# A change to a kernel

A Trainium2 kernel in Tile for eight cores. Each change is traced through the code before it is run; then its result is given, and at the end why.

## The inputs

From the reference program:

~~~python
kernel_name = 'mk_cond_seq_d2_seqx_r4_d7d582'
~~~

The reference program's inputs, by name, type and shape, before any split over the cores:

~~~text
x: bfloat16 [2, 1024, 256]
cond_1024: bfloat16 [2, 256]
L0_cond_W_mod: bfloat16 [256, 1536]
L0_cond_b_mod: bfloat16 [1536]
L0_cond_W_qkv: bfloat16 [256, 3072]
L0_cond_W_out: bfloat16 [1024, 256]
L0_cond_b_out: bfloat16 [256]
L0_cond_W1: bfloat16 [256, 1024]
L0_cond_b1: bfloat16 [1024]
L0_cond_W2: bfloat16 [1024, 256]
L0_cond_b2: bfloat16 [256]
L1_cond_norm_g: bfloat16 [256]
L1_cond_norm_b: bfloat16 [256]
L1_cond_Wq: bfloat16 [256, 256]
L1_cond_bq: bfloat16 [256]
L1_cond_Wk: bfloat16 [256, 256]
L1_cond_bk: bfloat16 [256]
L1_cond_Wv: bfloat16 [256, 256]
L1_cond_bv: bfloat16 [256]
L1_cond_emb_W: bfloat16 [256, 512]
L1_cond_emb_b: bfloat16 [512]
L1_cond_sn_g: bfloat16 [256]
L1_cond_sn_b: bfloat16 [256]
L1_cond_out_W: bfloat16 [256, 256]
L1_cond_out_b: bfloat16 [256]
~~~

## The kernel

This version passes the check below. Parts that the changes do not touch are left out, as marked.

~~~python
from contextlib import ExitStack
from concourse import bass, mybir
from concourse.libnrt import get_dma_mask_from_physical, logical_to_physical_core_id
from concourse.masks import make_identity
BF = mybir.dt.bfloat16
F32 = mybir.dt.float32
ALU = mybir.AluOpType
ACTF = mybir.ActivationFunctionType
AX = mybir.AxisListType
ET = mybir.EngineType
GROUP = [list(range(8))]
EPS = 1e-5
SET_LN_EXP, SET_GELU, SET_SILU = 6, 10, 18
SUM_LO, SUM_HI = 1e-22, 1e22
def input_shard_spec():
    return {"x": ("core_a", None, None), "cond_1024": ("core_a", None)}
def kernel(tc, ins, outs):
    nc = tc.nc
    with ExitStack() as ctx:
        const = ctx.enter_context(tc.sbuf_pool(name="const", bufs=1))
        wk = ctx.enter_context(tc.sbuf_pool(name="wk", bufs=2))
        ctx.enter_context(tc.manual_schedule())
        P = lambda shape, dt, name: const.tile(shape, dt, name=name)
        dma = nc.sync.dma_start
        def load_table(i):
            nc.scalar.add_instruction(mybir.InstLoadActFuncSet(
                name=nc.get_next_instruction_name(), engine=ET.Activation, act_func_set_id=i))
        RB = P([128, 3072], BF, "RB")
        cown = P([128, 256], BF, "cown")
        nc.gpsimd.memset(cown[:], 0.0)
        nc.gpsimd.dma_start(out=cown[0:1, :], in_=ins["cond_1024"][:, :])
        ident = P([128, 128], BF, "ident")
        make_identity(nc, ident[:])
        bm = P([128, 8], F32, "bm")
        nc.gpsimd.memset(bm[:], 1.0)
        nc.gpsimd.affine_select(out=bm[:], in_=bm[:], compare_op=ALU.is_ge, fill=0.0, base=0,
                                pattern=[[-16, 8]], channel_multiplier=1)
        nc.gpsimd.affine_select(out=bm[:], in_=bm[:], compare_op=ALU.is_ge, fill=0.0, base=15,
                                pattern=[[16, 8]], channel_multiplier=-1)
        nc.gpsimd.memset(RB[:], 0.0)
        xt = P([128, 2, 4, 256], BF, "xt")
        xv = ins["x"][0, :, :].rearrange("(g h p) f -> p h g f", p=128, h=2)
# ... lines 43 to 64 left out
        def load_bc(key, src):
            bcr[key] = P([128, 256], BF, "bc_" + key)
            dma(out=bcr[key][:], in_=src.to_broadcast([128, 256]))
# ... lines 68 to 104 left out
        def f_par():
            nc.vector.tensor_reduce(out=par[:], in_=bm[:].rearrange("p (a i) -> p i a", i=2), axis=AX.X, op=ALU.add)
        vv = P([128, 2, 8, 33], BF, "vv")
        nc.gpsimd.memset(vv[:, :, :, 32:33], 1.0)
        ots = [P([128, 8, 128], BF, f"ot{i}") for i in range(4)]
        for t in ots:
            nc.gpsimd.memset(t[:], 0.0)
        ga = [P([128, 8, 256], BF, f"ga{h}") for h in range(2)]
        b4_dve = (nc.vector.partition_id() // 4) * 4
        attn = ExitStack()
        ps = attn.enter_context(tc.psum_pool(name="ps", bufs=2))
        S_ = lambda shape=[128, 1024], dt=F32: ps.tile(shape, dt, name="s", tag="s", bufs=2)
        O_ = lambda: ps.tile([128, 2, 512], F32, name="o", tag="o", bufs=1)
        M_ = lambda shape=[128, 512], dt=F32: ps.tile(shape, dt, name="m", tag="m", bufs=2)
        mm = nc.tensor.matmul
        wu = S_()[:, 0:512]
        def warm(n):
            for _ in range(n):
                mm(wu, lhsT=zero[:, 0:128], rhs=zero[:], start=True, stop=True)
# ... lines 124 to 127 left out
        def colmm(out, r, off, first):
            mm(out, lhsT=r[:, off:off + 128], rhs=ones128[:, 0:1], start=first, stop=True, skip_group_check=True)
# ... lines 130 to 134 left out
        def stats(h, gs):
            st = wk.tile([128, 4, 6], F32, name="st")
            for g in gs:
                nc.vector.bn_stats(out=st[:, g, :], in_=xt[:, h, g, :])
            for g in gs:
                nc.vector.bn_aggr(out=mv[:, h, g, :], in_=st[:, g, :])
        def rstd(h):
            nc.scalar.activation(out=rs[:, h, :], in_=mv[:, h, :, 1], func=ACTF.Ln, bias=epsc[:])
            nc.scalar.activation(out=rs[:, h, :], in_=rs[:, h, :], func=ACTF.Exp, scale=-0.5)
        stats(0, [2, 3])
        stats(0, [0, 1])
# ... lines 146 to 149 left out
        se = wk.tile([128, 2], F32, name="se")
        sc_own = P([128, 2], BF, "sc_own")
        rstd(0)
        stats(1, [0])
        nc.vector.tensor_scalar(out=se[:], in0=pc, scalar1=-1.0, scalar2=80.0, op0=ALU.mult, op1=ALU.min)
        nc.scalar.activation(out=se[:], in_=se[:], func=ACTF.Exp)
        warm(4)
        def neg_mr(h):
            nc.vector.scalar_tensor_tensor(out=nmr[:, h, :], in0=mv[:, h, :, 0], scalar=-1.0, in1=rs[:, h, :],
                                           op0=ALU.mult, op1=ALU.mult)
        def norm_dve(h, g):
            nc.vector.tensor_scalar(out=xn[:, h, g, :], in0=xt[:, h, g, :], scalar1=mv[:, h, g, 0:1],
                                    scalar2=rs[:, h, g:g + 1], op0=ALU.subtract, op1=ALU.mult)
        def norm_act(h, g):
            nc.scalar.activation(out=xn[:, h, g, :], in_=xt[:, h, g, :], func=ACTF.Identity,
                                 scale=rs[:, h, g:g + 1], bias=nmr[:, h, g:g + 1])
        scB = P([128, 2, 128], BF, "scB")
        neg_mr(0)
# ... lines 168 to 172 left out
        norm_dve(0, 2)
        nc.vector.tensor_tensor(out=sc_own[:], in0=pc, in1=se[:], op=ALU.mult)
        stats(1, [1])
        pm = pct[:, 1, 0:4]
# ... lines 177 to 185 left out
        def transp(h, c, t):
            for g in range(4):
                nc.tensor.transpose(t[:, g * 128:(g + 1) * 128], xn[:, h, g, c * 128:(c + 1) * 128], ident[:])
        def modulate(h, c, t, eng):
            o = xnT[:, c, h * 512:(h + 1) * 512]
            if eng == "d":
                nc.vector.tensor_scalar(out=o, in0=t[:, 0:512], scalar1=modc[:, 2 + c:3 + c], scalar2=modc[:, c:c + 1],
                                        op0=ALU.mult, op1=ALU.add)
            else:
                nc.scalar.activation(out=o, in_=t[:, 0:512], func=ACTF.Identity, scale=modc[:, 2 + c:3 + c],
                                     bias=modc[:, c:c + 1])
        tE = [M_([128, 512], BF), M_([128, 512], BF)]
        for c in range(2):
            transp(0, c, tE[c])
        stats(1, [2])
        def modpart(c, lo, hi, eng):
            o = xnT[:, c, lo:hi]
            if eng == "d":
                nc.vector.tensor_scalar(out=o, in0=tE[c][:, lo:hi], scalar1=modc[:, 2 + c:3 + c],
                                        scalar2=modc[:, c:c + 1], op0=ALU.mult, op1=ALU.add)
            else:
                nc.scalar.activation(out=o, in_=tE[c][:, lo:hi], func=ACTF.Identity, scale=modc[:, 2 + c:3 + c],
                                     bias=modc[:, c:c + 1])
        modpart(0, 0, 512, "d")
        modpart(1, 0, 512, "a")
        stats(1, [3])
        ve = wk.tile([128, 4], F32, name="ve4")
        nc.vector.tensor_scalar(out=ve[:], in0=mv[:, 1, :, 1], scalar1=EPS, scalar2=None, op0=ALU.add)
        nc.gpsimd.tensor_tensor(out=rs[:, 1, :], in0=ve[:], in1=mhalf[:, 0:1].to_broadcast([128, 4]), op=ALU.pow)
        QT = [P([128, 1024], BF, f"QT{p}") for p in range(2)]
        KT = [P([128, 1024], BF, f"KT{p}") for p in range(2)]
        V = P([128, 8, 4, 65], BF, "V")
        nc.gpsimd.memset(V[:, :, :, 64:65], 1.0)
        steps = {}
        def qk(p, s, h, eng="d", part=None):
            key = ("qk", p, s, h)
            if part != 1:
                steps[key] = M_()
            t = steps[key]
            for c in range(2) if part is None else (part,):
# ... lines 226 to 229 left out
            dst = (QT if s == 0 else KT)[p][:, h * 512:(h + 1) * 512]
            if eng == "a":
                nc.scalar.copy(out=dst, in_=t[:])
            else:
                nc.vector.tensor_copy(out=dst, in_=t[:])
        def vtile(t2, part=None):
            if part != 1:
                steps[t2] = M_()
            t = steps[t2]
            for i in range(2) if part is None else (part,):
                for c in range(2):
                    mm(t[:, i * 256:(i + 1) * 256], lhsT=xnT[:, c, (t2 * 2 + i) * 128:(t2 * 2 + i + 1) * 128],
                       rhs=wqkv[:, 2, c, :], start=(c == 0), stop=(c == 1))
            if part == 0:
                return
            nc.vector.tensor_copy(out=V[:, t2 * 2:t2 * 2 + 2, :, 0:64],
                                  in_=t[:].rearrange("p (a h d) -> p a h d", a=2, h=4))
# ... lines 247 to 252 left out
        NU = len(units)
# ... lines 254 to 256 left out
        def emit_s(u):
            h, p, kt = units[u]
            s = S_()
            for e in range(2):
                r = slice(e * 64, (e + 1) * 64)
                mm(s[:, e * 512:(e + 1) * 512], lhsT=KT[p][r, kt * 128:(kt + 1) * 128],
                   rhs=QT[p][r, h * 512:(h + 1) * 512], start=True, stop=True)
            st_s[u] = s
        def emit_exp(u):
            pe = wk.tile([128, 1024], BF, name="pexp", bufs=5)
            nc.scalar.activation(out=pe[:], in_=st_s.pop(u)[:], func=ACTF.Exp, scale=0.125)
            st_p[u] = pe
        def emit_pv(u):
            h, p, kt = units[u]
            if kt == 0:
                acc[(h, p)] = O_()
            o = acc[(h, p)][:, :, 0:260].rearrange("q e (c d) -> q e c d", c=4)
            for e in range(2):
                for c in range(4):
                    mm(o[:, e, c, :], lhsT=st_p[u][:, e * 512 + c * 128:e * 512 + (c + 1) * 128],
                       rhs=V[:, kt, p * 2 + e, :], start=(kt == 0 and c == 0), stop=(kt == 7), skip_group_check=True)
        rall = P([128, 4, 2, 4], F32, "rall")
        def emit_norm(hp):
            o = acc.pop(hp)[:, :, 0:260].rearrange("q e (c d) -> q e c d", c=4)
            r = rall[:, hp[0] * 2 + hp[1], :, :]
            nc.vector.reciprocal(out=r, in_=o[:, :, :, 64])
            on = wk.tile([128, 4, 2, 64], BF, name="on")
            nc.vector.tensor_tensor(out=on[:].rearrange("q c e d -> q e c d"), in0=o[:, :, :, 0:64],
                                    in1=r.unsqueeze(3).to_broadcast([128, 2, 4, 64]), op=ALU.mult)
            return on
        def emit_send(hp, on, dve=(), guard=None):
            t = M_([128, 4, 128], BF)
            for c in range(4):
                nc.tensor.transpose(t[:, c, :], on[:, c, :, :].rearrange("q e d -> q (e d)"), ident[:])
# ... lines 291 to 304 left out
        def f_odd_tr():
            ts = [M_([128, 512], BF) for _ in range(2)]
            for c in range(2):
                transp(1, c, ts[c])
            for c in range(2):
                modulate(1, c, ts[c], "d")
        cols = P([128, 24], F32, "cols")
        colA = P([128, 2], F32, "colA")
        colB = P([128, 2], F32, "colB")
        scm = P([128, 2], F32, "scm")
        colt = {}
        def f_cols0(t):
            for j in range(4):
                colmm(t[:, j:j + 1], bmod, 768 + j * 128, j == 0)
                for c in range(2):
                    mm(t[:, j:j + 1], lhsT=wmod2[:, c, 256 + j * 128:384 + j * 128], rhs=sc_own[:, c:c + 1],
                       start=False, stop=True, skip_group_check=True)
        def f_cols0_ev(t):
            nc.vector.tensor_copy(out=cols[:, 8:10], in_=t[:, 0:2])
            nc.vector.tensor_scalar(out=scm[:], in0=t[:, 2:4], scalar1=1.0, scalar2=None, op0=ALU.add)
        def f_cols1(t):
            first = True
            for i, nm in enumerate(("L1_cond_norm_g", "L1_cond_norm_b", "L1_cond_sn_g", "L1_cond_sn_b")):
                for c in range(2):
                    colmm(t[:, i * 2 + c:i * 2 + c + 1], rows[nm], c * 128, first)
                    first = False
            for j in range(4):
                colmm(t[:, 8 + j:9 + j], rows["L1_cond_emb_b"], j * 128, False)
                for c in range(2):
                    mm(t[:, 8 + j:9 + j], lhsT=embw[:, c, j * 128:j * 128 + 128], rhs=sc_own[:, c:c + 1],
                       start=False, stop=True, skip_group_check=True)
        def f_cols1_ev(t):
            nc.vector.tensor_copy(out=cols[:, 0:8], in_=t[:, 0:8])
            nc.vector.tensor_copy(out=cols[:, 12:16], in_=t[:, 8:12])
            s1p = wk.tile([128, 2], F32, name="s1p")
            nc.vector.tensor_scalar(out=s1p[:], in0=cols[:, 12:14], scalar1=1.0, scalar2=None, op0=ALU.add)
            nc.vector.tensor_tensor(out=colA[:], in0=s1p[:], in1=cols[:, 4:6], op=ALU.mult)
            nc.vector.tensor_tensor(out=colB[:], in0=s1p[:], in1=cols[:, 6:8], op=ALU.mult)
            nc.vector.tensor_tensor(out=colB[:], in0=colB[:], in1=cols[:, 14:16], op=ALU.add)
        brows = {k: v[:] for k, v in bcr.items()}
        gmr = P([128, 2, 256], BF, "gmrows")
        def f_scB():
            nc.vector.tensor_copy(out=scB[:], in_=sc_own[:].unsqueeze(2).to_broadcast([128, 2, 128]))
        def f_brow(i):
            off, k = ((0, "gmsa"), (768, "gmlp"))[i]
            t = M_([128, 256])
            for c in range(2):
                mm(t[:], lhsT=scB[:, c, :], rhs=wmod2[:, c, off:off + 256], start=(c == 0), stop=(c == 1))
            nc.vector.tensor_tensor(out=gmr[:, i, :], in0=t[:], in1=brows["b_" + k], op=ALU.add)
            brows[k] = gmr[:, i, :]
        def f_memga():
            for t in ga:
                nc.gpsimd.memset(t[:], 0.0)
        woutb = P([128, 8, 256], BF, "woutb")
        w2b = P([128, 8, 256], BF, "w2b")
# ... lines 360 to 363 left out
        def f_fold_wout(q):
            sl = slice(q * 4, q * 4 + 4)
            nc.vector.tensor_tensor(out=woutb[:, sl, :], in0=wout[:, sl, :],
                                    in1=brows["gmsa"].unsqueeze(1).to_broadcast([128, 4, 256]), op=ALU.mult)
        def f_fold_w2(q):
            sl = slice(q * 4, q * 4 + 4)
            nc.vector.tensor_tensor(out=w2b[:, sl, :], in0=w2[:, sl, :],
                                    in1=brows["gmlp"].unsqueeze(1).to_broadcast([128, 4, 256]), op=ALU.mult)
        def f_resA():
            tmp = wk.tile([128, 256], F32, name="gbo")
            nc.gpsimd.tensor_tensor(out=tmp[:], in0=brows["gmsa"], in1=brows["b_out"], op=ALU.mult)
            nc.gpsimd.tensor_tensor(out=res0[:], in0=xown[:], in1=tmp[:].unsqueeze(1).to_broadcast([128, 2, 256]),
                                    op=ALU.add)
        def f_resB():
            nc.gpsimd.tensor_tensor(out=gb2[:], in0=brows["gmlp"], in1=brows["b2"], op=ALU.mult)
            nc.gpsimd.tensor_tensor(out=gob[:], in0=brows["gate"], in1=brows["out_b"], op=ALU.mult)
        def f_fold_ow():
            nc.gpsimd.tensor_tensor(out=owb[:], in0=lw["out_W"][:],
                                    in1=brows["gate"].unsqueeze(1).to_broadcast([128, 2, 256]), op=ALU.mult)
        x1 = P([128, 2, 256], F32, "x1")
        x2 = P([128, 2, 256], F32, "x2")
        res1 = P([128, 2, 256], F32, "res1")
        res2 = P([128, 2, 256], F32, "res2")
        hT = P([128, 2, 2, 128], BF, "hT")
        gT = P([128, 2, 8, 128], BF, "gT")
        lnv = {}
        def outproj(h, t, ps_=(0, 1)):
            for p in ps_:
                for g in range(4):
                    mm(t[:, 0:256], lhsT=OTr[(h, p)][:, bass.ds(b4_pe + g, 1), :].rearrange("p a j -> p (a j)"),
                       rhs=woutb[:, g * 2 + p, :], start=(p == 0 and g == 0), stop=(p == 1 and g == 3))
        def ln_stats(key, srcs, eng="a", mid=lambda: None):
            n = len(srcs)
            st = wk.tile([128, n, 6], F32, name="lst", bufs=4)
            if key not in lnv:
                lnv[key] = P([128, n, 2], F32, "lmv" + key), P([128, n], F32, "lrs" + key)
            m, r = lnv[key]
            for i, src in enumerate(srcs):
                nc.vector.bn_stats(out=st[:, i, :], in_=src)
            mid()
            for i in range(n):
                nc.vector.bn_aggr(out=m[:, i, :], in_=st[:, i, :])
            if eng == "p":
                ve = wk.tile([128, n], F32, name="lve", bufs=4)
                nc.vector.tensor_scalar(out=ve[:], in0=m[:, :, 1], scalar1=EPS, scalar2=None, op0=ALU.add)
                nc.gpsimd.tensor_tensor(out=r[:], in0=ve[:], in1=mhalf[:, 0:n], op=ALU.pow)
        def ln_rstd(key):
            m, r = lnv[key]
            nc.scalar.activation(out=r[:], in_=m[:, :, 1], func=ACTF.Ln, bias=epsc[:])
            nc.scalar.activation(out=r[:], in_=r[:], func=ACTF.Exp, scale=-0.5)
        def ln_apply(key, src, i=0):
            m, r = lnv[key]
            o = wk.tile([128, 256], BF, name="lno", bufs=4)
            nc.vector.tensor_scalar(out=o[:], in0=src, scalar1=m[:, i, 0:1], scalar2=r[:, i:i + 1], op0=ALU.subtract,
                                    op1=ALU.mult)
            return o
        def transpose2(o, t):
            for c in range(2):
                nc.tensor.transpose(t[:, c, :], o[:, c * 128:(c + 1) * 128], ident[:])
        def evac2(dst, t, sc, sh):
            for c in range(2):
                nc.vector.tensor_scalar(out=dst[:, c, :], in0=t[:, c, :], scalar1=sc[:, c:c + 1],
                                        scalar2=sh[:, c:c + 1], op0=ALU.mult, op1=ALU.add)
        def ff1_bias(t, half):
            for i in range(4):
                k = half * 4 + i
                mm(t[:, i * 128:(i + 1) * 128], lhsT=rows["L0_cond_b1"][:, k * 128:(k + 1) * 128], rhs=ones128[:],
                   start=(i == 0), stop=False, skip_group_check=True)
        def ff1(t, half, h, cs=(0, 1)):
            for i in range(4):
                k = half * 4 + i
                for c in cs:
                    mm(t[:, i * 128:(i + 1) * 128], lhsT=w1[:, c, k * 128:(k + 1) * 128], rhs=hT[:, h, c, :],
                       start=False, stop=(c == 1), skip_group_check=True)
        fl = P([128, 1], F32, "fl")
# ... lines 439 to 441 left out
        def g_local():
            c = wk.tile([128, 32], F32, name="gc")
            ra = rall[:].rearrange("q i e c -> q (i e c)")
            nc.vector.tensor_scalar(out=c[:], in0=ra, scalar1=1.0 / SUM_HI, scalar2=1.0 / SUM_LO, op0=ALU.max, op1=ALU.min)
            nc.vector.tensor_tensor(out=c[:], in0=c[:], in1=ra, op=ALU.is_equal)
            nc.vector.tensor_reduce(out=fl[:], in_=c[:], axis=AX.X, op=ALU.add)
        gct = P([128, 1], BF, "gct")
        def g_red():
            nc.vector.tensor_reduce(out=gct[:], in_=fg[:, :, 0], axis=AX.X, op=ALU.min)
        def g_flag(t):
            mm(t, lhsT=ones128[:], rhs=gct[:], start=True, stop=True)
        def g_int(t):
            nc.vector.tensor_scalar(out=slowi[:], in0=t, scalar1=32.0 * 128 - 0.5, scalar2=None, op0=ALU.is_lt)
        def g_load():
            gt["rv"] = nc.values_load(slowi[0:1, 0:1], engines=(ET.PE, ET.Activation, ET.DVE, ET.Pool, ET.SP), min_val=0,
                                      max_val=1, skip_runtime_bounds_check_because="written as 0 or 1 by a comparison")
        t0 = {}
        def f_t0_op(p):
            if p == 0:
                t0["po"] = M_([128, 256])
            outproj(0, t0["po"], (p,))
            if p == 1:
                nc.vector.tensor_tensor(out=x1[:, 0, :], in0=t0["po"][:], in1=res0[:, 0, :], op=ALU.add)
                ln_stats("l2_0", [x1[:, 0, :]], "p")
        def f_t0_apply():
            t0["o"] = ln_apply("l2_0", x1[:, 0, :])
        fill = {u: [] for u in range(NU + 1)}
        post = {u: [] for u in range(NU + 1)}
# ... lines 470 to 515 left out
        load_table(SET_GELU)
        colt0 = S_()
        pf0 = S_()
        def warma(n, t):
            for _ in range(n):
                mm(t[:, 0:512], lhsT=zero[:, 0:128], rhs=zero[:], start=True, stop=True)
        f_cols0(colt0)
        warma(1, pf0)
        t0t = ps.tile([128, 2, 128], BF, name="o", tag="o", bufs=1)
        emit_send(*pend, dve=[f_t0_apply], guard=lambda: (f_cols0_ev(colt0), g_local()))
        transpose2(t0["o"], t0t)
        for c in range(2):
            nc.scalar.activation(out=hT[:, 0, c, :], in_=t0t[:, c, :], func=ACTF.Identity, scale=scm[:, c:c + 1],
                                 bias=cols[:, 8 + c:9 + c])
        colt = M_()
        f_cols1(colt)
        f_cols1_ev(colt)
# ... lines 533 to 535 left out
        for half in range(2):
            ff1(pf0[:, half * 512:(half + 1) * 512], half, 0)
        nc.scalar.activation(out=gT[:, 0, :, :].rearrange("p a b -> p (a b)"), in_=pf0[:], func=ACTF.Gelu)
        nc.gpsimd.tensor_tensor(out=res1[:, 0, :], in0=x1[:, 0, :], in1=gb2[:], op=ALU.add)
        f_fold_ow()
        def ff2(h, t, ks=range(8)):
            for k in ks:
                mm(t[:], lhsT=gT[:, h, k, :], rhs=w2b[:, k, :], start=(k == 0), stop=(k == 7))
        xT2 = P([128, 2, 2, 128], BF, "xT2")
        ek = P([128, 2, 256], BF, "ek")
        qn = P([128, 2, 256], BF, "qn")
        qT = P([128, 2, 2, 128], BF, "qT")
        cx = P([128, 2, 2, 18], F32, "cx")
        gx = P([128, 8, 2, 36], F32, "gx")
        def l3_tr(h, t=None):
            o = ln_apply(f"l3_{h}", x2[:, h, :])
            t = t or T_([128, 2, 128], BF)
            transpose2(o, t)
            return t
        def l3_ev(h, t):
            evac2(xT2[:, h, :, :], t, cols[:, 0:2], cols[:, 2:4])
        def k_mm(h):
            pk = T_([128, 2, 128])
            for o in range(2):
                for c in range(2):
                    mm(pk[:, o, :], lhsT=lw["Wk"][:, c, o * 128:(o + 1) * 128], rhs=xT2[:, h, c, :],
                       start=(c == 0), stop=(c == 1))
            return pk
        def k_max(h, pk):
            nm = wk.tile([128, 2], BF, name="nm")
            nc.vector.tensor_reduce(out=nm[:], in_=pk[:], axis=AX.X, op=ALU.max, negate=True)
            dg = wk.tile([128, 2, 128], BF, name="dg")
            nc.vector.tensor_tensor(out=dg[:], in0=ident[:].unsqueeze(1).to_broadcast([128, 2, 128]),
                                    in1=nm[:].unsqueeze(2).to_broadcast([128, 2, 128]), op=ALU.mult)
            nc.vector.tensor_copy(out=cx[:, h, :, 17], in_=nm[:])
            return dg
        def kv_mm(h):
            pkt, pvt = T_([128, 256]), T_([128, 256])
            for c in range(2):
                mm(pkt[:], lhsT=xT2[:, h, c, :], rhs=lw["Wk"][:, c, :], start=(c == 0), stop=False,
                   skip_group_check=True)
            for c in range(2):
                mm(pvt[:], lhsT=xT2[:, h, c, :], rhs=lw["Wv"][:, c, :], start=(c == 0), stop=(c == 1))
            return pkt, pvt
        def k_shift(pkt, dg):
            for o in range(2):
                mm(pkt[:, o * 128:(o + 1) * 128], lhsT=ones128[:], rhs=dg[:, o, :], start=False, stop=(o == 1),
                   skip_group_check=True)
        def v_copy(h, t):
            nc.scalar.copy(out=vv[:, h, :, 0:32], in_=t[:].rearrange("p (a n) -> p a n", a=8))
        def ctx_mm(h):
            t = T_([128, 2, 33])
            for o in range(2):
                for j in range(4):
                    mm(t[j * 32:(j + 1) * 32, o, :], lhsT=ek[:, h, o * 128 + j * 32:o * 128 + (j + 1) * 32],
                       rhs=vv[:, h, o * 4 + j, :], start=(o == 0), stop=True, skip_group_check=True)
            return t
        def ctx_pack(h, t):
            tmp = wk.tile([128, 2, 16], F32, name="cxm")
            nc.vector.tensor_scalar(out=tmp[:], in0=t[:, :, 16:32], scalar1=par[:, 1:2], scalar2=None, op0=ALU.mult)
            nc.vector.tensor_copy(out=cx[:, h, :, 16:17], in_=t[:, :, 32:33])
            nc.vector.scalar_tensor_tensor(out=cx[:, h, :, 0:16], in0=t[:, :, 0:16], scalar=par[:, 0:1], in1=tmp[:],
                                           op0=ALU.mult, op1=ALU.add)
        def ctx_send(h):
            with tc.collective(replica_groups=GROUP, shared_outs=[gx[:, :, h, :]], sems=1) as cc:
                inc = cc.remote_dma_broadcast_einops(gx[:, :, h, :], cx[:, h, :, :].rearrange("p o n -> p (o n)"),
                                                     remote_sem=cc.sems[0], repeat="R p f -> S p R f")
                cc.wait_inc(cc.sems[0], inc, acquire=[gx[:, :, h, :]])
        def q_mm(h):
            t = T_([128, 256])
            mm(t[:], lhsT=ones128[:], rhs=rows["L1_cond_bq"], start=True, stop=False)
            for c in range(2):
                mm(t[:], lhsT=xT2[:, h, c, :], rhs=lw["Wq"][:, c, :], start=False, stop=(c == 1))
            return t
        bc16 = lambda t: t[:].unsqueeze(2).to_broadcast([128, 16, 16])
        def q_sub(t):
            qm = wk.tile([128, 16], F32, name="qm")
            qs = wk.tile([128, 256], F32, name="qs")
            v3 = t[:].rearrange("p (h d) -> p h d", h=16)
            nc.vector.tensor_reduce(out=qm[:], in_=v3, axis=AX.X, op=ALU.max)
            nc.vector.tensor_tensor(out=qs[:].rearrange("p (h d) -> p h d", h=16), in0=v3, in1=bc16(qm), op=ALU.subtract)
            return qs
        def q_fin(h, qs):
            qd = wk.tile([128, 16], F32, name="qd")
            s3 = qs[:].rearrange("p (h d) -> p h d", h=16)
            nc.vector.tensor_reduce(out=qd[:], in_=s3, axis=AX.X, op=ALU.add)
            nc.vector.reciprocal(out=qd[:], in_=qd[:])
            nc.vector.tensor_tensor(out=qn[:, h, :].rearrange("p (h d) -> p h d", h=16), in0=s3, in1=bc16(qd), op=ALU.mult)
        def q_tr(h):
            t = T_([128, 2, 128], BF)
            transpose2(qn[:, h, :], t)
            nc.vector.tensor_copy(out=qT[:, h, :, :], in_=t[:])
        def safe_attention():
            load_table(SET_LN_EXP)
            res = P([128, 2, 8, 128], BF, "slow")
            with tc.For_i(0, 8, 1) as hp:
                tq = M_([128, 2, 128])
                for h in range(2):
                    for c in range(2):
                        mm(tq[:, h, :], lhsT=wall[:, c, bass.ds(hp * 128, 128)],
                           rhs=xnT[:, c, bass.ds(gidx_pe * 128 + h * 512, 128)], start=(c == 0), stop=(c == 1))
                q2 = wk.tile([128, 2, 128], BF, name="q2", bufs=1)
                nc.vector.tensor_copy(out=q2[:], in_=tq[:])
                k2 = wk.tile([128, 1024], BF, name="k2", bufs=1)
                v2 = wk.tile([128, 8, 128], BF, name="v2", bufs=1)
                for n in range(2):
                    tk = S_()[:, 0:512]
                    for c in range(2):
                        mm(tk, lhsT=wall[:, c, bass.ds(hp * 128 + 1024, 128)],
                           rhs=xnT[:, c, n * 512:(n + 1) * 512], start=(c == 0), stop=(c == 1))
                    nc.vector.tensor_copy(out=k2[:, n * 512:(n + 1) * 512], in_=tk)
                    tv = S_()[:, 0:512].rearrange("q (a b) -> q a b", a=4)
                    for i in range(4):
                        for c in range(2):
                            mm(tv[:, i, :], lhsT=xnT[:, c, (n * 4 + i) * 128:(n * 4 + i + 1) * 128],
                               rhs=wall[:, c, bass.ds(hp * 128 + 2048, 128)], start=(c == 0), stop=(c == 1))
                    nc.vector.tensor_copy(out=v2[:, n * 4:n * 4 + 4, :], in_=tv)
                with tc.For_i(0, 2, 1) as h:
                    q3 = wk.tile([128, 128], BF, name="q3", bufs=1)
                    nc.vector.tensor_copy(out=q3[:], in_=q2[:, bass.ds(h, 1), :].rearrange("q a b -> q (a b)"))
                    on2 = wk.tile([128, 128], BF, name="on2", bufs=1)
                    for e in range(2):
                        r = slice(e * 64, (e + 1) * 64)
                        nm = wk.tile([128, 6], F32, name="snm")
                        s_ = S_()
                        s2 = [s_[:, n * 512:(n + 1) * 512] for n in range(2)]
                        for n in range(2):
                            mm(s2[n], lhsT=q3[r, :],
                               rhs=k2[r, n * 512:(n + 1) * 512], start=True, stop=True)
                            nc.vector.tensor_reduce(out=nm[:, n:n + 1], in_=s2[n], axis=AX.X, op=ALU.max)
                        nc.vector.tensor_scalar(out=nm[:, 2:3], in0=nm[:, 0:1], scalar1=nm[:, 1:2], scalar2=-0.125,
                                                op0=ALU.max, op1=ALU.mult)
                        pr = wk.tile([128, 1024], BF, name="pexp", bufs=5)
                        for n in range(2):
                            nc.scalar.activation(out=pr[:, n * 512:(n + 1) * 512], in_=s2[n], func=ACTF.Exp, scale=0.125,
                                                 bias=nm[:, 2:3], accum_out=nm[:, 3 + n:4 + n])
                        tt = M_([128, 8, 128], BF)
                        for n in range(8):
                            nc.tensor.transpose(tt[:, n, :], pr[:, n * 128:(n + 1) * 128], ident[:])
                        pT = wk.tile([128, 8, 128], BF, name="pT2", bufs=1)
                        nc.vector.tensor_copy(out=pT[:], in_=tt[:])
                        to = M_([128, 64])
                        for n in range(8):
                            mm(to[:], lhsT=pT[:, n, :], rhs=v2[:, n, r], start=(n == 0), stop=(n == 7))
                        nc.vector.tensor_tensor(out=nm[:, 5:6], in0=nm[:, 3:4], in1=nm[:, 4:5], op=ALU.add)
                        nc.vector.reciprocal(out=nm[:, 5:6], in_=nm[:, 5:6])
                        nc.vector.tensor_scalar(out=on2[:, r], in0=to[:], scalar1=nm[:, 5:6], scalar2=None, op0=ALU.mult)
                    to = M_([128, 128], BF)
                    nc.tensor.transpose(to[:], on2[:], ident[:])
                    nc.vector.tensor_copy(out=res[:, bass.ds(h, 1), bass.ds(hp, 1), :].rearrange("q a b c -> q (a b c)"),
                                          in_=to[:])
            with tc.For_i(0, 2, 1) as h:
                one = lambda t: t[:, bass.ds(h, 1), :].rearrange("q a b -> q (a b)")
                po = M_([128, 256])
                for k in range(8):
                    mm(po[:], lhsT=res[:, bass.ds(h, 1), k, :].rearrange("q a b -> q (a b)"), rhs=woutb[:, k, :],
                       start=(k == 0), stop=(k == 7))
                nc.vector.tensor_tensor(out=one(x1), in0=po[:], in1=one(res0), op=ALU.add)
                nc.gpsimd.tensor_tensor(out=one(res1), in0=one(x1), in1=gb2[:], op=ALU.add)
                ln_stats("s2", [one(x1)], "p")
                o = ln_apply("s2", one(x1))
                t = M_([128, 2, 128], BF)
                transpose2(o, t)
                for c in range(2):
                    nc.vector.tensor_scalar(out=hT[:, bass.ds(h, 1), c, :].rearrange("q a b -> q (a b)"), in0=t[:, c, :],
                                            scalar1=scm[:, c:c + 1], scalar2=cols[:, 8 + c:9 + c], op0=ALU.mult, op1=ALU.add)
            load_table(SET_GELU)
            with tc.For_i(0, 8, 1) as k:
                t = M_([128, 2, 128])
                mm(t[:], lhsT=rows["L0_cond_b1"][:, bass.ds(k * 128, 128)], rhs=ones128[:].unsqueeze(1).to_broadcast([128, 2, 128]),
                   start=True, stop=False)
                for c in range(2):
                    mm(t[:], lhsT=w1[:, c, bass.ds(k * 128, 128)], rhs=hT[:, :, c, :], start=False, stop=(c == 1))
                nc.scalar.activation(out=gT[:, :, bass.ds(k, 1), :].rearrange("q h a b -> q h (a b)"), in_=t[:], func=ACTF.Gelu)
            t = M_([128, 256])
            ff2(0, t)
            nc.vector.tensor_tensor(out=x2[:, 0, :], in0=t[:], in1=res1[:, 0, :], op=ALU.add)
            ln_stats("l2_1", [x1[:, 1, :]], "p")
        po1 = S_()[:, 0:256]
        pfo = O_()
        pf = [pfo[:, half, :] for half in range(2)]
        outproj(1, po1, (0,))
        for _ in range(2):
            mm(pf[0], lhsT=zero[:, 0:128], rhs=zero[:], start=True, stop=True)
        outproj(1, po1, (1,))
        py0, tfl = M_([128, 256]), M_([128, 1])
        ff2(0, py0)
        nc.vector.tensor_tensor(out=x1[:, 1, :], in0=po1, in1=res0[:, 1, :], op=ALU.add)
        ln_stats("l2_1", [x1[:, 1, :]], "p", mid=g_red)
        g_flag(tfl[:])
        g_int(tfl[:])
        for half in range(2):
            ff1_bias(pf[half], half)
        nc.vector.tensor_tensor(out=x2[:, 0, :], in0=py0[:], in1=res1[:, 0, :], op=ALU.add)
        g_load()
        with tc.If(gt["rv"] > 0, preferred_fallthrough_block=False):
            safe_attention()
        t21, t30 = M_([128, 2, 128], BF), M_([128, 2, 128], BF)
        o = ln_apply("l2_1", x1[:, 1, :])
        wt = S_()
        def warm3(n):
            for _ in range(n):
                mm(wt[:, 0:512], lhsT=zero[:, 0:128], rhs=zero[:], start=True, stop=True)
        warm3(4)
        transpose2(o, t21)
        warm3(1)
        def ev_h1():
            evac2(hT[:, 1, :, :], t21, scm, cols[:, 8:10])
        ln_stats("l3_0", [x2[:, 0, :]], "p", mid=ev_h1)
        nc.gpsimd.tensor_tensor(out=res1[:, 1, :], in0=x1[:, 1, :], in1=gb2[:], op=ALU.add)
        nc.gpsimd.tensor_tensor(out=res2[:, 0, :], in0=x2[:, 0, :], in1=gob[:], op=ALU.add)
        for c in range(2):
            for half in range(2):
                ff1(pf[half], half, 1, (c,))
        for half in range(2):
            nc.scalar.activation(out=gT[:, 1, half * 4:half * 4 + 4, :].rearrange("p a b -> p (a b)"), in_=pf[half],
                                 func=ACTF.Gelu)
        l3_tr(0, t30)
        l3_ev(0, t30)
        attn.close()
        tp = ctx.enter_context(tc.psum_pool(name="tp", bufs=1, reuse_waits="tile"))
        T_ = lambda shape=[128, 512], dt=F32: tp.tile(shape, dt, name="t", tag="t", bufs=7)
        wt = tp.tile([128, 512], F32, name="wt", tag="wt", bufs=1)
        def warm2(n):
            for _ in range(n):
                mm(wt[:], lhsT=zero[:, 0:128], rhs=zero[:], start=True, stop=True)
        load_table(SET_LN_EXP)
        py1 = T_([128, 256])
        ff2(1, py1)
        nc.vector.tensor_tensor(out=x2[:, 1, :], in0=py1[:], in1=res1[:, 1, :], op=ALU.add)
        ln_stats("l3_1", [x2[:, 1, :]])
        ln_rstd("l3_1")
        nc.gpsimd.tensor_tensor(out=res2[:, 1, :], in0=x2[:, 1, :], in1=gob[:], op=ALU.add)
        pk0 = k_mm(0)
        pkt0, pvt0 = kv_mm(0)
        pq0 = q_mm(0)
        dg0 = k_max(0, pk0)
        k_shift(pkt0, dg0)
        t31 = l3_tr(1)
        v_copy(0, pvt0)
        nc.scalar.activation(out=ek[:, 0, :], in_=pkt0[:], func=ACTF.Exp)
        l3_ev(1, t31)
        cp0 = ctx_mm(0)
        qs0 = q_sub(pq0)
        pk1 = k_mm(1)
        pkt1, pvt1 = kv_mm(1)
        dg1 = k_max(1, pk1)
        v_copy(1, pvt1)
        k_shift(pkt1, dg1)
        nc.scalar.activation(out=ek[:, 1, :], in_=pkt1[:], func=ACTF.Exp)
        nc.scalar.activation(out=qs0[:], in_=qs0[:], func=ACTF.Exp)
        ctx_pack(0, cp0)
        ctx_send(0)
        pq1 = q_mm(1)
        cp1 = ctx_mm(1)
        ctx_pack(1, cp1)
        ctx_send(1)
        qs1 = q_sub(pq1)
        nc.scalar.activation(out=qs1[:], in_=qs1[:], func=ACTF.Exp)
        q_fin(0, qs0)
        q_fin(1, qs1)
        q_tr(0)
        q_tr(1)
        pyy = [T_([128, 256]) for _ in range(2)]
        for h in range(2):
            mm(pyy[h][:], lhsT=ones128[:], rhs=rows["L1_cond_bv"], start=True, stop=False, skip_group_check=True)
        g8 = gx[:, bass.ds(b4_dve, 4), :, :].rearrange("p r t (o n) -> p (r t) o n", o=2)
        gm = wk.tile([128, 2], F32, name="gm")
        nc.vector.tensor_reduce(out=gm[:], in_=g8[:, :, :, 17].rearrange("p r o -> p o r"), axis=AX.X, op=ALU.min)
        wr = wk.tile([128, 8, 2], F32, name="wr")
        nc.vector.tensor_tensor(out=wr[:], in0=gm[:].unsqueeze(1).to_broadcast([128, 8, 2]), in1=g8[:, :, :, 17],
                                op=ALU.subtract)
        nc.scalar.activation(out=wr[:], in_=wr[:], func=ACTF.Exp)
        load_table(SET_SILU)
        wx = wk.tile([128, 2, 17, 8], F32, name="wx")
        nc.vector.tensor_tensor(out=wx[:].rearrange("p o n r -> p r o n"), in0=g8[:, :, :, 0:17],
                                in1=wr[:].unsqueeze(3).to_broadcast([128, 8, 2, 17]), op=ALU.mult)
        cs = wk.tile([128, 2, 17], F32, name="cs")
        nc.vector.tensor_reduce(out=cs[:], in_=wx[:], axis=AX.X, op=ALU.add)
        rc = wk.tile([128, 2], F32, name="rc")
        nc.vector.reciprocal(out=rc[:], in_=cs[:, :, 16])
        BD = P([128, 2, 8, 16], BF, "BD")
        for o in range(2):
            nc.vector.scalar_tensor_tensor(out=BD[:, o, :, :], in0=cs[:, o, 0:16].unsqueeze(1).to_broadcast([128, 8, 16]),
                                           scalar=rc[:, o:o + 1], in1=bm[:].unsqueeze(2).to_broadcast([128, 8, 16]),
                                           op0=ALU.mult, op1=ALU.mult)
        for h in range(2):
            for o in range(2):
                mm(pyy[h][:, o * 128:(o + 1) * 128], lhsT=qT[:, h, o, :], rhs=BD[:, o, :, :].rearrange("p h l -> p (h l)"),
                   start=False, stop=(o == 1), skip_group_check=True)
        tY = [T_([128, 2, 128], BF) for _ in range(2)]
        ln_stats("l4", [pyy[0][:], pyy[1][:]], "p")
        m4, r4 = lnv["l4"]
        nm4 = wk.tile([128, 1], F32, name="nm4")
        nc.vector.scalar_tensor_tensor(out=nm4[:], in0=m4[:, 1, 0:1], scalar=-1.0, in1=r4[:, 1:2], op0=ALU.mult, op1=ALU.mult)
        for h in range(2):
            if h == 0:
                o = ln_apply("l4", pyy[h][:], h)
            else:
                o = wk.tile([128, 256], BF, name="lno", bufs=4)
                nc.scalar.activation(out=o[:], in_=pyy[h][:], func=ACTF.Identity, scale=r4[:, 1:2], bias=nm4[:])
            for c in range(2):
                nc.tensor.transpose(tY[h][:, c, :], o[:, c * 128:(c + 1) * 128], ident[:])
        sT = P([128, 2, 2, 128], BF, "sT")
        for h in range(2):
            for c in range(2):
                nc.scalar.activation(out=sT[:, c, h, :], in_=tY[h][:, c, :], func=ACTF.Silu, scale=colA[:, c:c + 1],
                                     bias=colB[:, c:c + 1])
        og = P([128, 2, 256], BF, "og")
        outv = outs[0][:, :, :].rearrange("b (g h p) f -> h p (b g) f", p=128, h=2)
        pz = [T_([128, 256]) for _ in range(2)]
        for h in range(2):
            for c in range(2):
                mm(pz[h][:], lhsT=sT[:, c, h, :], rhs=owb[:, c, :], start=(c == 0), stop=(c == 1))
            nc.vector.tensor_tensor(out=og[:, h, :], in0=pz[h][:], in1=res2[:, h, :], op=ALU.add)
        with tc.collective(replica_groups=GROUP, shared_outs=[ga[0][:], ga[1][:]], sems=2) as cc:
            for arm in tc.SwitchCoreId([ET.Pool], n=128):
                me = arm.logical % 8
                base = arm.logical - me
                dst = logical_to_physical_core_id(base)
                src = logical_to_physical_core_id(arm.logical)
                mask = get_dma_mask_from_physical(src, dst)
                for h in range(2):
                    cc.remote_dma(ga[h][:, me, :], og[:, h, :], remote_sem=cc.sems[h], pid=dst % 8,
# ... lines 860 to 868 left out
~~~

## The check

Each version is built for the chip and then run in the instruction-level simulator with its race detector on. The run must end, and the outputs must be finite and agree with the reference within bounds. A version can fail by a data race, a semaphore race, a deadlock, NaN or inf, wrong values, a read of memory that it has not written, or a refusal by the build. The simulator fills memory that was never written with NaN and refuses most reads of bytes that still belong to an earlier tile. Tile gives a tile its slot at its first write; tiles of one tag take their slots in the order in which the code first writes them, while other ready work may be reordered; a deadlock over slots is found when the kernel is built.

## Change 1, to the kernel above

~~~diff
--- before.py
+++ after.py
@@ -615,16 +615,16 @@
             nc.vector.tensor_reduce(out=qm[:], in_=v3, axis=AX.X, op=ALU.max)
             nc.vector.tensor_tensor(out=qs[:].rearrange("p (h d) -> p h d", h=16), in0=v3, in1=bc16(qm), op=ALU.subtract)
             return qs
-        def q_fin(h, qs):
+        def q_fin(h, qs, eng):
             qd = wk.tile([128, 16], F32, name="qd")
             s3 = qs[:].rearrange("p (h d) -> p h d", h=16)
             nc.vector.tensor_reduce(out=qd[:], in_=s3, axis=AX.X, op=ALU.add)
             nc.vector.reciprocal(out=qd[:], in_=qd[:])
-            nc.vector.tensor_tensor(out=qn[:, h, :].rearrange("p (h d) -> p h d", h=16), in0=s3, in1=bc16(qd), op=ALU.mult)
+            eng.tensor_tensor(out=qn[:, h, :].rearrange("p (h d) -> p h d", h=16), in0=s3, in1=bc16(qd), op=ALU.mult)
         def q_tr(h):
             t = T_([128, 2, 128], BF)
             transpose2(qn[:, h, :], t)
-            nc.vector.tensor_copy(out=qT[:, h, :, :], in_=t[:])
+            nc.scalar.copy(out=qT[:, h, :, :], in_=t[:])
         def safe_attention():
             load_table(SET_LN_EXP)
             res = P([128, 2, 8, 128], BF, "slow")
@@ -707,9 +707,7 @@
                 for c in range(2):
                     mm(t[:], lhsT=w1[:, c, bass.ds(k * 128, 128)], rhs=hT[:, :, c, :], start=False, stop=(c == 1))
                 nc.scalar.activation(out=gT[:, :, bass.ds(k, 1), :].rearrange("q h a b -> q h (a b)"), in_=t[:], func=ACTF.Gelu)
-            t = M_([128, 256])
-            ff2(0, t)
-            nc.vector.tensor_tensor(out=x2[:, 0, :], in0=t[:], in1=res1[:, 0, :], op=ALU.add)
+            ff2(0, py0)
             ln_stats("l2_1", [x1[:, 1, :]], "p")
         po1 = S_()[:, 0:256]
         pfo = O_()
@@ -726,22 +724,21 @@
         g_int(tfl[:])
         for half in range(2):
             ff1_bias(pf[half], half)
-        nc.vector.tensor_tensor(out=x2[:, 0, :], in0=py0[:], in1=res1[:, 0, :], op=ALU.add)
         g_load()
         with tc.If(gt["rv"] > 0, preferred_fallthrough_block=False):
             safe_attention()
-        t21, t30 = M_([128, 2, 128], BF), M_([128, 2, 128], BF)
+        t21 = M_([128, 2, 128], BF)
         o = ln_apply("l2_1", x1[:, 1, :])
         wt = S_()
         def warm3(n):
             for _ in range(n):
                 mm(wt[:, 0:512], lhsT=zero[:, 0:128], rhs=zero[:], start=True, stop=True)
-        warm3(4)
         transpose2(o, t21)
-        warm3(1)
-        def ev_h1():
-            evac2(hT[:, 1, :, :], t21, scm, cols[:, 8:10])
-        ln_stats("l3_0", [x2[:, 0, :]], "p", mid=ev_h1)
+        warm3(2)
+        nc.vector.tensor_tensor(out=x2[:, 0, :], in0=py0[:], in1=res1[:, 0, :], op=ALU.add)
+        t30 = M_([128, 2, 128], BF)
+        evac2(hT[:, 1, :, :], t21, scm, cols[:, 8:10])
+        ln_stats("l3_0", [x2[:, 0, :]], "p")
         nc.gpsimd.tensor_tensor(out=res1[:, 1, :], in0=x1[:, 1, :], in1=gb2[:], op=ALU.add)
         nc.gpsimd.tensor_tensor(out=res2[:, 0, :], in0=x2[:, 0, :], in1=gob[:], op=ALU.add)
         for c in range(2):
@@ -776,12 +773,12 @@
         nc.scalar.activation(out=ek[:, 0, :], in_=pkt0[:], func=ACTF.Exp)
         l3_ev(1, t31)
         cp0 = ctx_mm(0)
-        qs0 = q_sub(pq0)
         pk1 = k_mm(1)
         pkt1, pvt1 = kv_mm(1)
         dg1 = k_max(1, pk1)
         v_copy(1, pvt1)
         k_shift(pkt1, dg1)
+        qs0 = q_sub(pq0)
         nc.scalar.activation(out=ek[:, 1, :], in_=pkt1[:], func=ACTF.Exp)
         nc.scalar.activation(out=qs0[:], in_=qs0[:], func=ACTF.Exp)
         ctx_pack(0, cp0)
@@ -792,8 +789,8 @@
         ctx_send(1)
         qs1 = q_sub(pq1)
         nc.scalar.activation(out=qs1[:], in_=qs1[:], func=ACTF.Exp)
-        q_fin(0, qs0)
-        q_fin(1, qs1)
+        q_fin(0, qs0, nc.gpsimd)
+        q_fin(1, qs1, nc.vector)
         q_tr(0)
         q_tr(1)
         pyy = [T_([128, 256]) for _ in range(2)]
@@ -819,21 +816,23 @@
             nc.vector.scalar_tensor_tensor(out=BD[:, o, :, :], in0=cs[:, o, 0:16].unsqueeze(1).to_broadcast([128, 8, 16]),
                                            scalar=rc[:, o:o + 1], in1=bm[:].unsqueeze(2).to_broadcast([128, 8, 16]),
                                            op0=ALU.mult, op1=ALU.mult)
-        for h in range(2):
-            for o in range(2):
+        for o in range(2):
+            for h in range(2):
                 mm(pyy[h][:, o * 128:(o + 1) * 128], lhsT=qT[:, h, o, :], rhs=BD[:, o, :, :].rearrange("p h l -> p (h l)"),
                    start=False, stop=(o == 1), skip_group_check=True)
         tY = [T_([128, 2, 128], BF) for _ in range(2)]
-        ln_stats("l4", [pyy[0][:], pyy[1][:]], "p")
-        m4, r4 = lnv["l4"]
+        for h in range(2):
+            ln_stats(f"l4_{h}", [pyy[h][:]], "p")
+        m4, r4 = lnv["l4_1"]
         nm4 = wk.tile([128, 1], F32, name="nm4")
-        nc.vector.scalar_tensor_tensor(out=nm4[:], in0=m4[:, 1, 0:1], scalar=-1.0, in1=r4[:, 1:2], op0=ALU.mult, op1=ALU.mult)
         for h in range(2):
             if h == 0:
-                o = ln_apply("l4", pyy[h][:], h)
+                o = ln_apply("l4_0", pyy[h][:])
+                nc.vector.scalar_tensor_tensor(out=nm4[:], in0=m4[:, 0, 0:1], scalar=-1.0, in1=r4[:], op0=ALU.mult,
+                                               op1=ALU.mult)
             else:
                 o = wk.tile([128, 256], BF, name="lno", bufs=4)
-                nc.scalar.activation(out=o[:], in_=pyy[h][:], func=ACTF.Identity, scale=r4[:, 1:2], bias=nm4[:])
+                nc.scalar.activation(out=o[:], in_=pyy[h][:], func=ACTF.Identity, scale=r4[:], bias=nm4[:])
             for c in range(2):
                 nc.tensor.transpose(tY[h][:, c, :], o[:, c * 128:(c + 1) * 128], ident[:])
         sT = P([128, 2, 2, 128], BF, "sT")
~~~

### Trace

1. The hunks in order.
   - `q_fin` gains `eng`, which issues the final multiply into `qn`.
   - `q_tr` evacuates its PSUM tile (tag "t") with `nc.scalar.copy`.
   - `safe_attention` drops its last M_ tile and its `x2[:, 0, :]` write, and calls `ff2(0, py0)`.
   - The `x2[:, 0, :]` add moves from before `g_load()` to after the If. `t30` is created later, warm matmuls fall from five to two, and `evac2` comes out of `mid`.
   - `q_sub(pq0)` moves behind `k_shift(pkt1, dg1)`.
   - `q_fin(0)` uses gpsimd, `q_fin(1)` vector.
   - The `pyy` accumulation loops swap to o outer, h inner.
   - `l4` splits into `l4_0` and `l4_1`, and `nm4` moves.

2. `eng.tensor_tensor(out=qn[:, h, :]..., in0=s3, in1=bc16(qd))` on gpsimd: are the operands legal? `qs` and `qd` are wk tiles and `qn` a const tile, all SBUF. The Trainium skill's PSUM page bars GpSimd from PSUM; no PSUM operand appears. Shapes are [128,16,16] on all three, and a broadcast operand on gpsimd already occurs in `f_resA`. DVE's reciprocal writes `qd` and ACT's Exp writes `qs0`; both are tile accesses, so Tile places the waits. Each Q7 core handles its own partitions, and no partition crosses.

3. Can that Pool instruction be caught in a cycle behind `ctx_send`? Both sends precede `q_fin(0, ...)`. Even if `wait_inc` blocks the Pool queue, arrivals need every core's `cx`, made by `k_max`, `ctx_pack(0)` and `ctx_pack(1)` on DVE. Those use `pk0`, `pk1`, `cp0`, `cp1`, `nm` and `par`, never `qn`. Every core can therefore send before its `q_fin`, and the wait ends. DVE's `q_fin(1)` does not need Pool. PE's `q_tr(0)` waits for Pool after `ctx_mm(1)` has been issued. No cycle.

4. `nc.scalar.copy(out=qT[:, h, :, :], in_=t[:])`: ACT reads bf16 from PSUM into bf16 SBUF, shape [128,2,128] on both sides. A PSUM read may be any dtype at element alignment. Copy is a filler in every activation set per the Trainium skill's ScalarE page, so LN_EXP being active suffices. On ACT the two copies follow the `qs1` Exp and precede the `wr` Exp. They wait for PE transposes, which do not wait for `wr`. The later matmul reads `qT` as a tracked tile.

5. `py0` now lives across the If: does tag "m", with `bufs=2`, starve? Before the If, `py0` and `tfl` hold two slots; `g_int` is the last reader of `tfl`, leaving one slot free. Inside, the M_ tiles run by hand:
   - hp body: `tq` is written, copied to `q2`, done.
   - h body, e=0: `tt` is transposed into and copied to `pT`, done; `to` is written and read into `on2[:, 0:64]`, done. e=1: the same. Then a [128,128] `to` is transposed into and copied to `res`.
   - second h loop: `po` is read by the `x1` add before `t` is first written; `t` is read by the hT writes.
   - k loop: `t` is read by Gelu.
   
   At no point are two of them live at once, and each next writer depends only on the earlier reader. The first trip, a middle trip and the last trip use the same single slot. The removed `t = M_([128, 256])` would have come last.

6. Would a fixed rotation of slots instead make `tq` wait for `py0`, whose reader lies after the If? The Tile description gives slots from a free pool at first write, not by position, so the free one is taken. `pfo` similarly holds its bias across the If, though its tag has no users inside. A small residue of risk stays here, since the allocator's loop handling is not printed.

7. After the If: `t21` is first written by `transpose2(o, t21)` in the free slot. Then the DVE add reads `py0` and frees it. `t30` is first written in `l3_tr(0, t30)`, after both `x2` and the l3_0 statistics. At that time `t21` has been read by `evac2` and `py0` is gone, so two suffice. `wt = S_()` keeps its place in tag "s", with `po1` read before the If.

8. Values of `x2[:, 0, :]`. Fast path: `ff2(0, py0)` before the If, with the add after it using `res1[:, 0, :]` from Pool. Slow path: `gT` and `res1` are rewritten, then `ff2(0, py0)` repeats with `start=(k == 0)`; `first_mm` clears the bank's bits, so k=0 overwrites, k=1..6 add and k=7 ends. The add afterwards sees the new `py0` and `res1`. `py0` is a kernel-scope name bound before `safe_attention()` is called. No earlier reader of `x2[:, 0, :]` is printed between the old and new positions; `ln_stats("l3_0", ...)` comes after.

9. `evac2(hT[:, 1, :, :], t21, scm, cols[:, 8:10])` now precedes the statistics. `t21` is complete by dependency, and `scm` and `cols` were written in `f_cols0_ev`. `mid` defaults to an empty lambda.

10. `q_sub(pq0)` later: tag "t" has seven slots. At `pvt1`, live tiles are `pq0`, `cp0`, `pkt1`, `pvt1` and perhaps `pk1`, with `py1`, `pk0`, `pkt0`, `pvt0` and `t31` already read in code order. Five fit. `pq1` makes six at most, with `pq0` read before it. On DVE `k_max(1)` runs first and needs nothing from `qs0`; ACT does the `ek` Exp and then `qs0` Exp after it is written.

11. The `pyy` loops: each tile has its own bank, started by the bias matmul with `start=True`. The order is now h0o0, h1o0, h0o1, h1o1, with disjoint columns 0:128 and 128:256 in each bank. All have `start=False`, so each adds once onto the bias, where bits were set. No `first_mm` intervenes. The sum is unchanged.

12. `l4_h`: n=1 gives `lst` [128,1,6], mean/variance [128,1,2] and rstd [128,1] under fresh names. `mhalf[:, 0:1]` is within its used width. `m4[:, 0, 0:1]` and `r4[:]` belong to `l4_1`. `ln_apply("l4_0", ...)` uses i=0. `nm4` is written in trip h=0 after `ln_apply` and first read in trip h=1 by ACT; Tile orders Pool to DVE to ACT. The wk tags `lst` and `lve` have four buffers. The growth is some bytes.

13. `emit_send` is partly left out and other hidden lines define `T_`-free details; none is changed. Weighing: operands, activation sets, accumulation flags and names all hold. The riskiest new access is the DVE read of `py0` after the If, closed because inside `safe_attention` each M_ tile's reader, such as `nc.vector.tensor_copy(out=pT[:], in_=tt[:])`, comes before the next M_ tile's first write, so the one free slot suffices. If this reasoning misjudges the allocator, a build-time deadlock would come first. The forecast is a pass.

Verdict before the run: it passes the check (chance of passing: 81 in 100).

### Result

The version deadlocked.

~~~text
concourse.bass_interp.DeadlockException: Deadlock detected!
Tile m_1062 (needed by I-1050, BassTileLoopBlock from kernel.py::631) is waiting for a slot of tag 'm' (without tag= or offset=, a tile's tag is its name) of pool 'ps' (bufs=2); only 1 of that tag's slots is held (by m_1010), but this control-flow block can't start until as many are free as its body uses.
If the tiles on a line above must be live at the same time, raise bufs= for their tag or give some of them another tag.
Core 0, ins I-1183, BassTileLoopBlock from kernel.py::687 deadlocked waiting for instruction I-1182, InstTensorCopy from kernel.py::685 to complete in instruction I-1183
Core 0, ins I-1183, BassTileLoopBlock from kernel.py::687 deadlocked waiting for instruction I-1100, BassTileBranchHintPlaceholder from kernel.py::653 to start in instruction I-1183
Core 0, ins I-1183, BassTileLoopBlock from kernel.py::687 deadlocked waiting for instruction I-1053, BassTileBranchHintPlaceholder from kernel.py::631 to start in instruction I-1183
Core 0, ins I-1183, BassTileLoopBlock from kernel.py::687 deadlocked waiting for instruction I-1050, BassTileLoopBlock from kernel.py::631 to start in instruction I-1183
Core 0, ins I-1183, BassTileLoopBlock from kernel.py::687 deadlocked waiting for instruction I-1102, BassTileBranchHintPlaceholder from kernel.py::653 to start in instruction I-1183
Core 0, ins I-1183, BassTileLoopBlock from kernel.py::687 deadlocked waiting for instruction I-1063, InstMatmult from kernel.py::635 to start in instruction I-1183
Core 0, ins I-1183, BassTileLoopBlock from kernel.py::687 deadlocked waiting for instruction I-1181, InstMatmult from kernel.py::684 to start in instruction I-1183
Core 0, ins I-1183, Ba
~~~

## Trying a fix

The message says that m_1062, needed by loop block I-1050 (kernel.py::631), waits for tag 'm' while m_1010 holds one of two slots; the block needs as many free as its body uses. That body is the `hp` loop; m_1010 is `py0`. The change places its last use, the `x2[:, 0, :]` add, after the If and also calls `ff2(0, py0)` inside. So the loop waits for a slot whose release comes after it. The chain at 687 is behind this loop; its last line is cut at "Ba". A repair must release `py0` before the If and give the slow path its own late tile. Four banks in "s", two in "o" and two in "m" fill PSUM, so `bufs` cannot grow. `pfo` crosses safely, since no body uses "o".

~~~diff
--- before.py
+++ after.py
@@ -708,5 +708,7 @@
                     mm(t[:], lhsT=w1[:, c, bass.ds(k * 128, 128)], rhs=hT[:, :, c, :], start=False, stop=(c == 1))
                 nc.scalar.activation(out=gT[:, :, bass.ds(k, 1), :].rearrange("q h a b -> q h (a b)"), in_=t[:], func=ACTF.Gelu)
-            ff2(0, py0)
+            t = M_([128, 256])
+            ff2(0, t)
+            nc.vector.tensor_tensor(out=x2[:, 0, :], in0=t[:], in1=res1[:, 0, :], op=ALU.add)
             ln_stats("l2_1", [x1[:, 1, :]], "p")
         po1 = S_()[:, 0:256]
@@ -725,4 +727,5 @@
         for half in range(2):
             ff1_bias(pf[half], half)
+        nc.vector.tensor_tensor(out=x2[:, 0, :], in0=py0[:], in1=res1[:, 0, :], op=ALU.add)
         g_load()
         with tc.If(gt["rv"] > 0, preferred_fallthrough_block=False):
@@ -736,5 +739,4 @@
         transpose2(o, t21)
         warm3(2)
-        nc.vector.tensor_tensor(out=x2[:, 0, :], in0=py0[:], in1=res1[:, 0, :], op=ALU.add)
         t30 = M_([128, 2, 128], BF)
         evac2(hT[:, 1, :, :], t21, scm, cols[:, 8:10])
~~~

With the add before `g_load()`, `py0` and `tfl` are both read before the If, so both slots of tag 'm' are free for every loop block, as in the passing kernel. The slow path writes `x2[:, 0, :]` from its own tile. After the If only `t21` and `t30` use the tag. The rest of the change stays: at most six of seven "t" slots are live at `pq1`, and the Pool multiply touches SBUF only. A second fault hidden there is the remaining risk, judged small. Chance of passing: 90 in 100.

The patched version passed the check.

The pass confirms that freeing `py0` before the If removes the deadlock; the patched version was not run on a chip. It cures the fault. It gives up the late `x2[:, 0, :]` add and the reuse of `py0` in the slow path. "A repair must release `py0` before the If" is too strong: the bodies' `M_` tiles could be drawn through `S_`, since `po1` is read before the If and `wt` first written after it.

## Why change 1 failed

The body of the `hp` loop creates `tq`, then `tt` and `to` for each of two values of `e`, then a last `to`: six M_ tiles. The tag has only two slots and the versions with both free pass, so the demand is at most two; the message shows that one free slot was too few. Before the change, the add ahead of `g_load()` left both free.

On a chip. The build stops while the instructions are being ordered, so no program exists and nothing reaches a chip.

The trace in hindsight. Step 5 went wrong. It found the right holder, `py0`, and the right count of one free slot, then concluded that "each next writer depends only on the earlier reader" and that one slot suffices. It treated the loop body as straight-line code in which tiles take and return slots singly.

Step 6 nearly asked the right question but tested only rotation against a free pool. It settled on "the free one is taken", with a small residue of risk, without asking what a block needs before it starts. Step 13 rested the pass on the same claim, though it did name a build-time deadlock as the way to be wrong.

The printed code showed the conflict: `M_` tiles under `tc.For_i(0, 8, 1)`, `bufs=2`, and a reader of `py0` moved past `tc.If`. That an If is scheduled as a discrete unit hints at reserving slots for the whole block, though the exact rule is known only from the message.

The patched version keeps the gpsimd multiply of step 2 and the ACT copy of step 4, and it passed with them.

To carry over. When a change keeps a pool tile live across an If or loop, subtract its slot from the tag's `bufs` and compare the rest with what each control-flow body using that tag must have free at its start, rather than with what is live at one time inside it.
